# A change to a kernel

A Trainium2 kernel in raw Bass. Each change is traced through the code before it is run; then its result is given, and at the end why.

## The inputs

The reference program's inputs, by name, type and shape:

~~~text
x: float32 [8, 56, 56, 256]
L0_conv_qkv_w: float32 [768, 256]
L0_conv_qkv_b: float32 [768]
L0_conv_lepe_w: float32 [256, 1, 3, 3]
L0_conv_lepe_b: float32 [256]
L0_conv_out_w: float32 [256, 256]
L0_conv_out_b: float32 [256]
L1_conv_wg: float32 [3, 3, 256]
L1_conv_wg1: float32 [3, 3, 256]
L1_conv_g_gamma: float32 [256]
L1_conv_g_beta: float32 [256]
L1_conv_g_mean: float32 [256]
L1_conv_g_var: float32 [256]
L1_conv_g1_gamma: float32 [256]
L1_conv_g1_beta: float32 [256]
L1_conv_g1_mean: float32 [256]
L1_conv_g1_var: float32 [256]
L1_conv_out_gamma: float32 [256]
L1_conv_out_beta: float32 [256]
L1_conv_out_mean: float32 [256]
L1_conv_out_var: float32 [256]
L2_conv_w_qkv: float32 [256, 768]
L2_conv_b_qkv: float32 [768]
L2_conv_w_g1: float32 [256, 64]
L2_conv_b_g1: float32 [64]
L2_conv_w_g2: float32 [64, 2]
L2_conv_b_g2: float32 [2]
L2_conv_dw_kernel: float32 [3, 3, 1, 256]
L2_conv_dw_bias: float32 [256]
L2_conv_w_proj: float32 [256, 256]
L2_conv_b_proj: float32 [256]
L3_conv_w: float32 [3, 3, 256, 256]
~~~

## The kernel

This version passes the check below. Parts that the changes do not touch are left out, as marked.

~~~python
from contextlib import ExitStack
import numpy as np
import concourse.bass as bass
from concourse import mybir
ALU = mybir.AluOpType
ACT = mybir.ActivationFunctionType
AX = mybir.AxisListType
F32 = mybir.dt.float32
BF16 = mybir.dt.bfloat16
F16 = mybir.dt.float16
U32 = mybir.dt.uint32
SP, POOL = mybir.EngineType.SP, mybir.EngineType.Pool
P = 128
H = W = 56
C = 256
N = H * W
PW = W + 2
PN = (H + 2) * PW
TAPS = 9
CHUNK = 448
CHUNKS = N // CHUNK
TOK = 112
R0, S0 = 7, 8
REG0, TOK0 = R0 * R0, S0 * S0
TOPK = 4
HD = 32
TILES = 4
KEYS0 = TOPK * TOK0
KEPT = KEYS0 // 8
VS = 4
LAPS = (REG0 - 1) // (2 * VS)
SECOND_HALF = {1: range(0, 3), 2: range(3, 6), 3: range(6, 9)}
FIRST_HALF = {4: range(0, 2), 5: range(2, 4), 6: range(4, 6), 7: range(6, 8), 8: range(8, 9)}
REMOVED = -1.0e30
SCALE0 = float(C) ** -0.5
ORDER = (4, 5, 0, 1, 2, 3)
VECTOR = (4, 5, 3)
R2, S2 = 8, 7
# ... lines 39 to 44 left out
DT = 0.2
STEPS = 5
BN_EPS = 0.001
# ... lines 48 to 51 left out
    def __init__(self, sem, per, credit=0):
        self.sem, self.per, self.credit = sem, per, credit
    def at(self, img, k):
        return self.sem, img * self.per + (k + self.credit)
def build_blocks(nc, x, w0_qkv, b0_qkv, w0_lepe, b0_lepe, w0_out, b0_out,
# ... lines 57 to 59 left out
    B = x.shape[0]
    with ExitStack() as ctx:
        stages = []
        def sb(name, shape, dt=F32):
            return ctx.enter_context(nc.sbuf_tensor(name, shape, dt))
        def dram(name, shape, dt=F32):
            return nc.dram_tensor(name, shape, dt, kind="Internal").ap()
        def stage(name, per, credit=0):
            stages.append(Stage(ctx.enter_context(nc.semaphore(name)), per, credit))
            return stages[-1]
# ... lines 70 to 78 left out
        bank = ctx.enter_context(nc.psum_tensor("bank", [P, 8, 512], F32))
        res = sb("res", [P, 2, N])
# ... lines 81 to 88 left out
        mat = sb("mat", [P, 6, P])
# ... lines 90 to 92 left out
        bg2s = sb("bg2s", [1, 2 + REG2])
        posd_s = sb("posd_s", [REG2, 3, REG2])
        diag_g1 = sb("diag_g1", [P, TAPS, 2, P])
        bias0 = sb("bias0", [P, 3, 2])
        bias2 = sb("bias2", [P, 3, 2])
        small = sb("small", [P, 64])
        lepe_w = sb("lepe_w", [P, 2, TAPS])
        dw2_w = sb("dw2_w", [P, 2, TAPS])
        g_w = sb("g_w", [P, 2, TAPS])
        g1_w = sb("g1_w", [P, 2, TAPS])
        bns = sb("bns", [P, 2, 12])
        bnc = sb("bnc", [P, 3, 2, 2])
        stats = sb("stats", [P, 2, CHUNKS, 6])
        mv = sb("mv", [P, 2, 2])
        ms = sb("ms", [P, 2, 2])
        grp = sb("grp", [P, 2, 2])
        gm = sb("gm", [P, 8])
        SC = 13056
        scratch = sb("scratch", [P, SC])
        ident = mat[:, 0, :]
        lepe_b, out0_b = small[:, 0:2], small[:, 2:4]
        dw2_b, proj_b = small[:, 4:6], small[:, 6:8]
        top = [0]
        def carve(n, **shape):
            assert top[0] + n <= SC, (top[0], n)
            v = scratch[:, top[0]:top[0] + n]
            top[0] += n
            return v
        top[0] = 0
        tok = carve(2 * 4 * C).rearrange("p (s k c) -> p s k c", s=2, k=4)
        top[0] = 0
        qks_flat = carve(2 * R0 * 2 * TOK0)
        qks = [qks_flat[:, 0:2 * R * 2 * T].rearrange("p (k w a t) -> p k w a t", k=2, w=R, a=2) for R, T in ((R0, TOK0), (R2, TOK2))]
        vrow = carve(2 * CHUNK).rearrange("p (a n) -> p a n", a=2)
        vtk = carve(R2 * C).rearrange("p (w c) -> p w c", w=R2)
        pool_flat, mean_flat, qkr_flat = carve(2 * H * R2), carve(2 * REG2), carve(4 * REG2)
        pool_a = [pool_flat[:, 0:2 * H * R].rearrange("p (q y w) -> p q y w", q=2, y=H) for R in (R0, R2)]
        pool_m = [mean_flat[:, 0:2 * R * R].rearrange("p (q r) -> p q r", q=2) for R in (R0, R2)]
        qkr = [qkr_flat[:, 0:4 * R * R].rearrange("p (k a r) -> p k a r", k=2, a=2) for R in (R0, R2)]
        aff = carve(REG2)
        v8 = carve(8)
        i8 = carve(8).bitcast(U32)
        idx_row = carve(REG2 * TOPK).bitcast(U32)
# ... lines 136 to 183 left out
        diff_y = scratch[:, 0:2 * ROWS1 * PW].rearrange("p (q y x) -> p q y x", q=2, x=PW)
        V2A = VOFF2 + REG2 * VW2 + 16
        def v2_view(a, shift):
            o = a * V2A + VOFF2 + shift
            return vpad[:, o:o + REG2 * VW2].rearrange("p (w y x) -> p w y x", y=8, x=8)
        VP0 = vpad[:, 0:2 * PN].rearrange("p (a y x) -> p a y x", a=2, y=H + 2)
        passed = ctx.enter_context(nc.semaphore("passed"))
        const_in = stage("const_in", 0)
        wraw_in = stage("wraw_in", 0)
        w_turned = stage("w_turned", 0)
        w_copied = stage("w_copied", 0)
        zeroed = stage("zeroed", 0)
        x_in = [stage(f"x_in{s}", 16 * (4 - s)) for s in range(2)]
        x_turned = stage("x_turned", 2 * CHUNKS)
        x_evac_a = stage("x_evac_a", CHUNKS)
        x_evac_v = stage("x_evac_v", CHUNKS)
        gn_ms = stage("gn_ms", LAYERS)
        gn_grp = stage("gn_grp", LAYERS)
        gn_var = stage("gn_var", LAYERS)
        gn_sqrt = stage("gn_sqrt", LAYERS)
        gn_coef = stage("gn_coef", LAYERS)
        xn_a = stage("xn_a", LAYERS)
        xn_v = stage("xn_v", LAYERS)
        res_done = stage("res_done", LAYERS, 1)
        bn_sqrt = stage("bn_sqrt", 0)
# ... lines 209 to 236 left out
        NR = (R0, R2)
# ... lines 238 to 254 left out
        NT = REG0 * TILES
        scored = stage("scored", NT)
        s_copied = stage("s_copied", NT, 4)
        topk_step = ctx.enter_context(nc.semaphore("topk_step"))
# ... lines 259 to 283 left out
        NP2 = REG2 // 2
# ... lines 285 to 293 left out
        out2_evac = stage("out2_evac", NP2, 2)
        w3_half = stage("w3_half", 0)
        w3_made = stage("w3_made", 0)
        part_made = [stage(f"part_made{k}", 2) for k in range(3)]
        rest_made = stage("rest_made", 2)
        c3_mm = stage("c3_mm", CHUNKS)
        c3_added = stage("c3_added", 2 * CHUNKS, 3)
        diag_made = [stage(f"diag_made{k}", 1) for k in range(4)]
        om_mm = [stage(f"om_mm{l}", 2 * NR[l]) for l in range(2)]
        om_evac = [stage(f"om_evac{l}", 2 * NR[l], 4) for l in range(2)]
        om_added = [stage(f"om_added{l}", 2 * NR[l], 4) for l in range(2)]
        y_turned = stage("y_turned", 2 * CHUNKS)
        y_evac = stage("y_evac", 2 * CHUNKS)
        y_out = [stage(f"y_out{s}", 16 * (4 - s)) for s in range(2)]
        wraw = xnp[:, :, :, :].rearrange("p q y x -> p (q y x)")
        w0raw = wraw[:, 0:6 * C].rearrange("p (m c) -> p m c", m=6)
        o0raw = wraw[:, 6 * C:8 * C].rearrange("p (m c) -> p m c", m=2)
        BLK = (S0 * S0 * R0, S2 * S2 * R2)
        SS, RR = (S0, S2), (R0, R2)
        def region_view(img3, l, row):
            s = SS[l]
            return img3[:, bass.ds(row * s, s), :].rearrange("p y (w x) -> p w y x", x=s)
        CREDITS = [st for st in stages if st.credit]
        CONSTS = 16 * (7 + 9 + 10)
        block = ctx.enter_context(nc.Block())
        def sp_project(sp, img, l):
            R, T = RR[l], (TOK0, TOK2)[l]
            qd, kd, vd = ((q_dram, k_dram, v_dram), (q2_dram, k2_dram, v2_dram))[l]
            with sp.Fori(0, R) as i:
                sp.wait_ge(*qk_evac_a[l].at(img, 3 * i + 3))
                sp.sem_inc(passed, 1)
                sp.wait_ge(*qkv_evac_v[l].at(img, 3 * i + 3))
                sp.dma_start(qd[:, bass.ds(i * R, R)], qks[l][:, 0]).then_inc(qk_out[l].sem, 16)
                sp.dma_start(kd[:, bass.ds(i * R, R)], qks[l][:, 1]).then_inc(qk_out[l].sem, 16)
                sp.wait_ge(*vtk_evac[l].at(img, 4 * i + 4))
                sp.dma_start(vd[bass.ds(i * R, R)].rearrange("w t c -> t w c"), vtk[0:T, 0:R]).then_inc(v_out[l].sem, 16)
            idd = (idx0_dram, idx2_dram)[l]
            sp.wait_ge(*idx_found[l].at(img, 1))
            sp.dma_start(idd[:, :], i8[0:R * R, 0:TOPK]).then_inc(idx_out[l].sem, 16)
            sp.wait_ge(*idx_out[l].at(img, 16))
            sp.dma_start(idx_row[0:1, 0:R * R * TOPK], idd.rearrange("(o r) t -> o (r t)", o=1)).then_inc(idx_in[l].sem, 16)
            sp.wait_ge(*idx_in[l].at(img, 16))
            sp.wait_ge(*qk_out[l].at(img, 32 * R))
            sp.wait_ge(*v_out[l].at(img, 16 * R))
        def numbers(engine, at, n, limit):
            return nc.values_load_multi_w_load_instructions(idx_row[0:1, bass.ds(at, n)], engines=(engine,), min_val=0, max_val=limit - 1)[1]
        def sp_gather0(sp, img):
            def gather(r, s, v, wait, wait_v):
                ids = numbers(SP, r * TOPK, TOPK, REG0)
                if wait:
                    sp.wait_ge(*scored.at(img, (r - 1) * TILES))
                sp.dma_start(qg[:, s], q_dram[:, bass.ds(r, 1)].rearrange("p r a t -> p (r a) t")).then_inc(kq_in[s].sem, 16)
                for t in range(TOPK):
                    sp.dma_start(kg[:, s, t], k_dram[:, bass.ds(ids[t], 1)].rearrange("p r a t -> p (r a) t")).then_inc(kq_in[s].sem, 16)
                if wait_v:
                    sp.wait_ge(*pv_done.at(img, r - VS + 1))
                for t in range(TOPK):
                    sp.dma_start(vg[64 * (t % 2):64 * (t % 2) + 64, v, t // 2], v_dram[bass.ds(ids[t], 1)].rearrange("r t c -> (r t) c")).then_inc(v_in[v].sem, 16)
            sp.sem_inc(passed, 1)
            for r in range(VS):
                gather(r, r % 2, r, r >= 2, False)
            with sp.Fori(1, REG0 // VS) as i:
                for v in range(VS):
                    gather(VS * i + v, v % 2, v, True, True)
            gather(REG0 - 1, 0, 0, True, True)
        def sp_gather2(sp, img):
            sp.wait_ge(*gwt_done.at(img, 1))
            sp.dma_start(gw_dram, gwt[0:REG2, :]).then_inc(gw_out.sem, 16)
            sp.wait_ge(*gw_out.at(img, 16))
            for i in range(2):
                sp.dma_start(gws[64 * i:64 * i + 64], gw_dram.rearrange("(o w i) t -> i o w t", i=2, o=1)[i].to_broadcast([64, NP2, TOPK])).then_inc(gw_in.sem, 16)
            sp.wait_ge(*q2_zeroed.at(img, 1))
            def gather(u, s, wait):
                sp.sem_inc(passed, 1)
                ids = numbers(SP, 2 * u * TOPK, 2 * TOPK, REG2)
                if wait:
                    sp.wait_ge(*scored2.at(img, u - 1))
                sp.dma_start(q2g[:, s, :, :, 0:TOK2].rearrange("p i a t -> p (i a) t"), q2_dram[:, bass.ds(2 * u, 2)].rearrange("p r a t -> p (r a) t")).then_inc(kq2_in[s].sem, 16)
                for i in range(2):
                    for t in range(TOPK):
                        sp.dma_start(k2g[:, s, i, t], k2_dram[:, bass.ds(ids[i * TOPK + t], 1)].rearrange("p r a t -> p (r a) t")).then_inc(kq2_in[s].sem, 16)
            gather(0, 0, False)
            gather(1, 1, False)
            with sp.Fori(1, NP2 // 2) as n:
                gather(2 * n, 0, True)
                gather(2 * n + 1, 1, True)
        def pool_gather2(pool, img):
            def gather(u, s, wait):
# ... lines 382 to 384 left out
                for i in range(2):
                    for t in range(TOPK):
                        pool.dma_start(v2g[TOK2 * (t % 2):TOK2 * (t % 2) + TOK2, s, i, t // 2],
                                     v2_dram[bass.ds(ids[i * TOPK + t], 1)].rearrange("r t c -> (r t) c")).then_inc(v2_in[s].sem, 16)
            pool.wait_ge(*v_out[1].at(img, 16 * R2))
            pool.wait_ge(*idx_in[1].at(img, 16))
            pool.sem_inc(passed, 1)
# ... lines 392 to 396 left out
        def sp_store(sp, img):
            for g in range(CHUNKS):
                s = g % 2
                sp.wait_ge(*y_evac.at(img, 2 * g + 2))
                sp.dma_start(out[img, 8 * g:8 * g + 8].rearrange("(k y) x c -> (y x) k c", k=4), tok[0:TOK, s]).then_inc(y_out[s].sem, 16)
            sp.wait_ge(*y_out[0].at(img, 64))
            sp.sem_inc(passed, 1)
            sp.wait_ge(*y_out[1].at(img, 48))
            sp.sem_inc(passed, 1)
        def pe_gn(pe, img, n):
            pe.wait_ge(*gn_ms.at(img, n + 1))
            pe.matmul(bank[:, 7, 0:4], lhsT=mat[:, 1, :], rhs=ms[:, :, :].rearrange("p q s -> p (q s)"), start=True, stop=True).then_inc(gn_grp.sem, 1)
            pe.wait_ge(*xn_a.at(img, n + 1))
            pe.wait_ge(*xn_v.at(img, n + 1))
        def weight(l, q, kind, a):
            return w0t[:, q, kind, a, :] if l == 0 else w2s[:, q, kind * C + a * P:kind * C + (a + 1) * P]
        def pe_project(pe, img, l):
            R, T, n = RR[l], (TOK0, TOK2)[l], BLK[l]
            pe.wait_ge(*pooled[l].at(img, 1))
            for kind in range(2):
                for a in range(2):
                    o = (2 * kind + a) * 64
                    for q in range(2):
                        m = pe.matmul(bank[:, 6, o:o + R * R], lhsT=weight(l, q, kind, a), rhs=pool_m[l][:, q, :], start=q == 0, stop=q == 1)
            m.then_inc(qkr_mm[l].sem, 1)
            pe.wait_ge(*qkr_evac[l].at(img, 1))
            for a in range(2):
                m = pe.matmul(bank[0:R * R, 7, 0:R * R], lhsT=qkr[l][:, 0, a], rhs=qkr[l][:, 1, a], start=a == 0, stop=a == 1)
            m.then_inc(aff_mm[l].sem, 1)
            if l == 1:
                for a in range(2):
                    m = pe.matmul(bank[0:REG2, 5, 0:REG2], lhsT=wg1s[:, a, :], rhs=qkr[1][:, 0, a], start=a == 0, stop=a == 1)
                m.then_inc(hid_mm.sem, 1)
                pe.wait_ge(*hid_relu.at(img, 1))
                pe.sem_inc(passed, 1)
                pe.matmul(bank[0:REG2, 4, 0:2], lhsT=hid[0:REG2, :], rhs=wg2s[:, 0:2], start=True, stop=False)
                pe.matmul(bank[0:REG2, 4, 0:2], lhsT=bg2s[:, 2:2 + REG2], rhs=bg2s[:, 0:2], start=False, stop=True).then_inc(gate_mm.sem, 1)
                pe.wait_ge(*gwt_done.at(img, 1))
                pe.sem_inc(passed, 1)
            pe.wait_ge(*idx_found[l].at(img, 1))
            pe.sem_inc(passed, 1)
            with pe.Fori(0, R) as i:
                for n_, m in enumerate(ORDER):
                    kind, a = m // 2, m % 2
                    if m < 3:
                        pe.wait_ge(*qk_evac_a[l].at(img, 3 * i + m - 2))
                    else:
                        pe.wait_ge(*qkv_evac_v[l].at(img, 3 * i + VECTOR.index(m) - 2))
                    for q in range(2):
                        mm = pe.matmul(bank[:, m, 0:n], lhsT=weight(l, q, kind, a),
                                       rhs=region_view(xnp[:, q, 1:H + 1, 1:W + 1], l, i), start=q == 0, stop=q == 1)
                    mm.then_inc(qkv_mm[l].sem, 1)
                pe.wait_ge(*qkv_evac_v[l].at(img, 3 * i + 2))
                for u in range(4):
                    pe.wait_ge(*vtk_evac[l].at(img, 4 * i + u - 1))
                    pe.sem_inc(passed, 1)
                    for w in range(2 * u, min(2 * u + 2, R)):
                        for a in range(2):
                            t = pe.transpose(bank[0:T, 6 + u % 2, (w % 2) * C + a * P:(w % 2) * C + (a + 1) * P],
                                             vrow[:, a, w * T:(w + 1) * T], ident)
                    t.then_inc(v_turned[l].sem, 1)
        def pe_attend0(pe, img):
            def score(r, s, j):
                pe.wait_ge(*s_copied.at(img, r * TILES + j - 3))
                for a in range(2):
                    m = pe.matmul(bank[64 * a:64 * a + 64, j, 0:KEYS0], lhsT=qg[32 * j:32 * j + 32, s, a, :],
                                  rhs=kg[32 * j:32 * j + 32, s, :, a, :], start=True, stop=True)
                m.then_inc(scored.sem, 1)
# ... lines 465 to 481 left out
            def turn_out(r):
                pe.wait_ge(*o_norm.at(img, r + 1))
                pe.wait_ge(*lepe_evac.at(img, 2 * (r // R0) + 2))
                pe.sem_inc(passed, 1)
                pe.matmul(bank[:, 4, 2 * P:3 * P], lhsT=ident, rhs=att[:, :, bass.ds(r * TOK0, TOK0)], start=True, stop=False)
                pe.matmul(bank[:, 4, 2 * P:3 * P], lhsT=osb[:, :, :].rearrange("p j d -> p (j d)"), rhs=ident, start=False, stop=True).then_inc(o_turned.sem, 1)
            def lepe(row, a, taps, wait=True):
# ... lines 489 to 493 left out
                if taps[-1] == TAPS - 1:
                    m.then_inc(lepe_mm.sem, 1)
            def region(r, v, nth_next, nth, first=False, second=False, last=False, ahead=None):
                s = v % 2
                if not first:
# ... lines 499 to 521 left out
            pe.wait_ge(*diag_made[0].at(img, 1))
            pe.wait_ge(*v_padded[0].at(img, R0))
            pe.wait_ge(*vtk_evac[0].at(img, 4 * R0))
            pe.sem_inc(passed, 1)
# ... lines 526 to 559 left out
            def piece(i, n):
                if n == 2:
                    pe.wait_ge(*ax_evac.at(img, 2 * i + 2))
                conv(i, n // 2, n % 2)
# ... lines 564 to 647 left out
        def pe_store(pe, img):
            pe.wait_ge(*res_done.at(img, LAYERS))
            for g in range(CHUNKS):
                for k2 in range(2):
                    b = 4 + (2 * g + k2) % 4
                    if g >= 2:
                        pe.wait_ge(*y_evac.at(img, 2 * g + k2 - 3))
                    for k in range(2):
                        for q in range(2):
# ... lines 657 to 659 left out
        def act_gn(act, img, n):
            act.wait_ge(*gn_var.at(img, n + 1))
            act.activation(gm[:, 2:3], gm[:, 1:2], ACT.Sqrt).then_inc(gn_sqrt.sem, 1)
            act.wait_ge(*gn_coef.at(img, n + 1))
            act.activation(xnp[:, 1, 1:H + 1, 1:W + 1], res[:, 1, :].rearrange("p (y x) -> p y x", x=W), ACT.Identity,
                           bias=gm[:, 4:5], scale=gm[:, 3:4]).then_inc(xn_a.sem, 1)
# ... lines 666 to 694 left out
        def act_attend2(act, img):
            def exp(u, s):
                act.wait_ge(*logit2.at(img, u + 1))
                act.wait_ge(*weighted2.at(img, u - 1))
                act.activation(e2[:, s], lg2[:, s], ACT.Exp, bias=max2[:, s:s + 1], scale=SCALE2, accum_out=z2[:, s:s + 1]).then_inc(exped2.sem, 1)
            def pair(u, s, last=False):
# ... lines 701 to 705 left out
                for a in range(2):
                    m = act.activation(att[:, a, bass.ds(u * HK2, HK2)], bank[:, 4 + s, 2 * a * TOK2:2 * (a + 1) * TOK2], ACT.Identity,
                                       bias=dw2_b[:, a:a + 1])
                m.then_inc(out2_evac.sem, 1)
            act.wait_ge(*v_padded[1].at(img, R2))
            act.wait_ge(*qk_out[1].at(img, 32 * R2))
            act.wait_ge(*v_out[1].at(img, 16 * R2))
            exp(0, 0)
            with act.Fori(0, NP2 // 2 - 1) as n:
# ... lines 715 to 718 left out
        def act_layer3(act, img):
            for q in range(2):
                act.activation(parts[0][:, q], xnp[:, q], ACT.Copy).then_inc(part_made[0].sem, 1)
            for q in range(2):
                act.wait_ge(*rest_made.at(img, q + 1))
                act.activation(parts[1][:, q], xnp[:, q], ACT.Copy).then_inc(part_made[1].sem, 1)
        def act_attend0(act, img):
            def copy(r, s, j):
                act.wait_ge(*scored.at(img, r * TILES + j + 1))
                act.activation(sc_sb[:, s, j, :], bank[:, j, 0:KEYS0], ACT.Copy, scale=SCALE0).then_inc(s_copied.sem, 1)
# ... lines 729 to 734 left out
            def evac(r, j):
                act.wait_ge(*p_turned.at(img, r * TILES + j + 1))
                act.activation(pt[:, j % 2], bank[:, 4, 0:2 * P].rearrange("p (c n) -> p c n", c=2), ACT.Copy).then_inc(pt_evac.sem, 1)
            def out_evac(r):
                act.wait_ge(*o_turned.at(img, r + 1))
                act.activation(att[:, :, bass.ds(r * TOK0, TOK0)], bank[:, 4, 2 * P:3 * P].rearrange("p (a t) -> p a t", a=2), ACT.Copy).then_inc(o_evac.sem, 1)
            def evac_lepe(row, a):
                act.wait_ge(*lepe_mm.at(img, 2 * row + a + 1))
                act.activation(att[:, a, bass.ds(row * BLK[0], BLK[0])], bank[:, 7, 0:BLK[0]], ACT.Identity, bias=lepe_b[:, a:a + 1]).then_inc(lepe_evac.sem, 1)
            def region(r, s, first=False, second=False, last=False):
                if not first:
# ... lines 746 to 748 left out
                for j in range(TILES):
# ... lines 750 to 753 left out
                    if j > 0:
                        evac(r, j - 1)
            act.wait_ge(*v_padded[0].at(img, R0))
            act.wait_ge(*qk_out[0].at(img, 32 * R0))
            act.wait_ge(*v_out[0].at(img, 16 * R0))
            evac_lepe(0, 0)
            for j in range(TILES):
# ... lines 761 to 797 left out
            def rows(i):
                return xnp[:, :, bass.ds(i * ROWS1 + 1, ROWS1), 1:W + 1]
            def finish(i):
                act.wait_ge(*h_ready.at(img, STEPS * i + STEPS))
                for q in range(2):
                    m = act.activation(acc[:, q], hB[:, q], ACT.Relu, bias=bnc[:, 2, q, 1:2], scale=bnc[:, 2, q, 0:1])
                m.then_inc(y1_ready.sem, 1)
# ... lines 805 to 832 left out
            with act.Fori(1, CH1 - 1) as i:
                chunk(i)
            chunk(CH1 - 1, last=True)
            finish(CH1 - 1)
        def act_store(act, img):
            for g in range(CHUNKS):
                for k2 in range(2):
                    act.wait_ge(*y_turned.at(img, 2 * g + k2 + 1))
                    if g >= 2 and k2 == 0:
                        act.wait_ge(*y_out[g % 2].at(img, 16 * (g // 2)))
                    act.activation(tok[0:TOK, g % 2, 2 * k2:2 * k2 + 2].rearrange("p k (c q) -> p k q c", q=2),
                                   bank[0:TOK, 4 + (2 * g + k2) % 4, :].rearrange("p (k q c) -> p k q c", k=2, q=2), ACT.Copy).then_inc(y_evac.sem, 1)
        def dve_gn(dve, img, n, eps):
            for q in range(2):
                for g in range(CHUNKS):
                    dve.bn_stats(stats[:, q, g, :], res[:, q, g * CHUNK:(g + 1) * CHUNK])
            dve.drain()
            for q in range(2):
                dve.bn_aggr(mv[:, q, :], stats[:, q].rearrange("p g s -> p (g s)"))
            dve.drain()
            dve.tensor_copy(ms[:, :, 0], mv[:, :, 0])
            dve.tensor_tensor(ms[:, :, 1], mv[:, :, 0], mv[:, :, 0], ALU.mult)
            dve.drain()
            dve.tensor_tensor(ms[:, :, 1], ms[:, :, 1], mv[:, :, 1], ALU.add)
            dve.drain().then_inc(gn_ms.sem, 1)
            dve.wait_ge(*gn_grp.at(img, n + 1))
            dve.tensor_copy(grp[:, :, :], bank[:, 7, 0:4].rearrange("p (q s) -> p q s", q=2))
            dve.drain()
            dve.tensor_tensor(gm[:, 0:2], grp[:, 0, :], grp[:, 1, :], ALU.add)
            dve.drain()
            dve.tensor_tensor(gm[:, 5:6], gm[:, 0:1], gm[:, 0:1], ALU.mult)
            dve.drain()
            dve.tensor_tensor(gm[:, 1:2], gm[:, 1:2], gm[:, 5:6], ALU.subtract)
            dve.drain()
            dve.tensor_scalar(gm[:, 1:2], gm[:, 1:2], 0.0, eps, ALU.max, ALU.add)
            dve.drain().then_inc(gn_var.sem, 1)
            dve.wait_ge(*gn_sqrt.at(img, n + 1))
            dve.reciprocal(gm[:, 3:4], gm[:, 2:3])
            dve.drain()
            dve.tensor_scalar(gm[:, 4:5], gm[:, 0:1], gm[:, 3:4], -1.0, ALU.mult, ALU.mult)
            dve.drain().then_inc(gn_coef.sem, 1)
            dve.tensor_scalar(xnp[:, 0, 1:H + 1, 1:W + 1], res[:, 0, :].rearrange("p (y x) -> p y x", x=W),
                              gm[:, 3:4], gm[:, 4:5], ALU.mult, ALU.add).then_inc(xn_v.sem, 1)
            dve.wait_ge(*xn_v.at(img, n + 1))
            dve.wait_ge(*xn_a.at(img, n + 1))
            dve.sem_inc(passed, 1)
        def dve_diag(dve, k, w, dst=None):
            d = diag if dst is None else dst
            for t in range(TAPS):
                for a in range(2):
                    dve.tensor_scalar(d[:, t, a, :], ident, w[:, a, t:t + 1], None, ALU.mult)
            dve.drain().then_inc(diag_made[k].sem, 1)
        def dve_project(dve, img, l):
            R, T, n, s = RR[l], (TOK0, TOK2)[l], BLK[l], SS[l]
            for q in range(2):
                dve.tensor_reduce(pool_a[l][:, q], xnp[:, q, 1:H + 1, 1:W + 1].rearrange("p y (w x) -> p y w x", x=s), AX.X, ALU.add)
            dve.drain()
            pa, pm = pool_a[l], pool_m[l]
            for q in range(2):
                dve.tensor_reduce(pm[:, q].rearrange("p (v w) -> p v w", v=R), pa[:, q].rearrange("p (v y) w -> p v w y", y=s), AX.X, ALU.add)
            dve.drain()
            dve.tensor_scalar(pm, pm, 1.0 / (s * s), None, ALU.mult)
            dve.drain().then_inc(pooled[l].sem, 1)
            dve.wait_ge(*qkr_mm[l].at(img, 1))
            bias = (bias0, bias2)[l]
            for kind in range(2):
                for a in range(2):
                    o = (2 * kind + a) * 64
                    dve.tensor_scalar(qkr[l][:, kind, a], bank[:, 6, o:o + R * R], bias[:, kind, a:a + 1], None, ALU.add)
            dve.drain().then_inc(qkr_evac[l].sem, 1)
            dve.wait_ge(*aff_mm[l].at(img, 1))
            dve.tensor_scalar(aff[0:R * R, 0:R * R], bank[0:R * R, 7, 0:R * R], (1.0, SCALE2)[l], None, ALU.mult)
            dve.drain()
            dve.max(v8[0:R * R], aff[0:R * R, 0:R * R])
            dve.drain()
            dve.max_index(i8[0:R * R], v8[0:R * R], aff[0:R * R, 0:R * R])
            dve.drain().then_inc(idx_found[l].sem, 1)
            if l == 1:
                dve_gate(dve, img)
            with dve.Fori(0, R) as i:
                for m in VECTOR:
                    kind, a = m // 2, m % 2
                    dve.wait_ge(*qkv_mm[l].at(img, 6 * i + ORDER.index(m) + 1))
                    if kind == 1:
                        dve.wait_ge(*qk_out[l].at(img, 32 * i))
                        dst = qks[l][:, 1, :, a, :]
                    else:
                        if m == 4:
                            dve.wait_ge(*v_padded[l].at(img, i))
                            dve.wait_ge(*v_turned[l].at(img, 4 * i))
                        dst = vrow[:, a, 0:n].rearrange("p (w t) -> p w t", w=R)
                    dve.tensor_scalar(dst, bank[:, m, 0:n].rearrange("p (w t) -> p w t", w=R), bias[:, kind, a:a + 1], None, ALU.add).then_inc(qkv_evac_v[l].sem, 1)
        def dve_gate(dve, img):
            g = sig[0:REG2]
# ... lines 927 to 962 left out
        def dve_attend2(dve, img):
            def gw(u):
                return gws[:, bass.ds(u, 1), :].rearrange("p u t -> p (u t)").unsqueeze(2).to_broadcast([P, TOPK, TOK2])
            v3 = lambda a: a.rearrange("p (t n) -> p t n", t=TOPK)
            def logits(u, s):
                dve.wait_ge(*scored2.at(img, u + 1))
                dve.wait_ge(*exped2.at(img, u - 1))
                dve.tensor_tensor(v3(lg2[:, s]), v3(bank[:, s, 0:KEYS2]), gw(u), ALU.mult)
                dve.drain()
                dve.reduce_max(max2[:, s:s + 1], lg2[:, s], AX.X)
                dve.drain()
                dve.tensor_scalar(max2[:, s:s + 1], max2[:, s:s + 1], -SCALE2, None, ALU.mult).then_inc(logit2.sem, 1)
            def weights(u, s):
                dve.wait_ge(*exped2.at(img, u + 1))
                dve.reciprocal(rz2[:, s:s + 1], z2[:, s:s + 1])
                dve.drain()
                dve.wait_ge(*turned2.at(img, u - 1))
                dve.scalar_tensor_tensor(v3(w2p[:, s]), v3(e2[:, s]), rz2[:, s:s + 1], gw(u), ALU.mult, ALU.mult).then_inc(weighted2.sem, 1)
            dve.wait_ge(*v_padded[1].at(img, R2))
            dve.wait_ge(*qk_out[1].at(img, 32 * R2))
            dve.wait_ge(*v_out[1].at(img, 16 * R2))
            dve.wait_ge(*gw_in.at(img, 32))
            logits(0, 0)
            with dve.Fori(0, NP2 // 2 - 1) as n:
                logits(2 * n + 1, 1)
                weights(2 * n, 0)
                logits(2 * n + 2, 0)
                weights(2 * n + 1, 1)
            logits(NP2 - 1, 1)
            weights(NP2 - 2, 0)
            weights(NP2 - 1, 1)
        def dve_layer3(dve, img):
            for q in range(2):
                dve.wait_ge(*part_made[0].at(img, q + 1))
                dve.tensor_tensor(xnp[:, q], xnp[:, q], parts[0][:, q], ALU.subtract)
                dve.drain().then_inc(rest_made.sem, 1)
            for q in range(2):
                dve.wait_ge(*part_made[1].at(img, q + 1))
                dve.tensor_tensor(parts[2][:, q], xnp[:, q], parts[1][:, q], ALU.subtract)
                dve.drain().then_inc(part_made[2].sem, 1)
            def chunk(g, b):
                dve.wait_ge(*c3_mm.at(img, g + 1))
                for o in range(2):
                    r = res[:, o, bass.ds(g * CHUNK, CHUNK)]
                    dve.tensor_tensor(r, r, bank[:, b + o, 0:CHUNK], ALU.add).then_inc(c3_added.sem, 1)
            with dve.Fori(0, CHUNKS // 2) as i:
                chunk(2 * i, 0)
                chunk(2 * i + 1, 2)
            chunk(CHUNKS - 1, 0)
            dve.drain().then_inc(res_done.sem, 1)
        def dve_attend0(dve, img):
            def pair(r, s, h):
                j0 = 2 * h
                dve.wait_ge(*s_copied.at(img, r * TILES + j0 + 2))
                dve.wait_ge(*exped.at(img, (r - 1) * TILES + j0 + 2))
                dve.sem_inc(passed, 1)
                n = 0
                for k in range(4):
                    for j in (j0, j0 + 1):
                        src = sc_sb[:, s, j] if k == 0 else rem[:, j]
                        if k > 0:
                            dve.wait_ge(topk_step, n - 1)
                        dve.max(best[:, s, j, 8 * k:8 * k + 8], src).then_inc(topk_step, 1)
                        n += 1
                    for j in (j0, j0 + 1):
                        src = sc_sb[:, s, j] if k == 0 else rem[:, j]
                        dve.wait_ge(topk_step, n - 1)
                        ins = dve.match_replace(rem[:, j], best[:, s, j, 8 * k:8 * k + 8], src, REMOVED)
                        ins.then_inc(topk_step, 1)
                        n += 1
                dve.tensor_scalar(nmax[:, s, j0:j0 + 2], best[:, s, j0:j0 + 2, 0], -1.0, None, ALU.mult).then_inc(topped.sem, 2)
                dve.wait_ge(topk_step, n)
                dve.sem_clear(topk_step)
            def norm(r, s):
                dve.wait_ge(*exped.at(img, (r + 1) * TILES))
                dve.reciprocal(rz[:, s], zsum[:, s])
                dve.drain()
                dve.wait_ge(*pv_done.at(img, r + 1))
                dve.wait_ge(*o_turned.at(img, r))
                dve.tensor_tensor(osb[:, :, :], bank[:, 5 + s, 0:P].rearrange("p (j d) -> p j d", j=TILES),
                                  rz[:, s].unsqueeze(2).to_broadcast([P, TILES, HD]), ALU.mult).then_inc(o_norm.sem, 1)
            def region(r, s, first=False):
                pair(r, s, 0)
                pair(r, s, 1)
                if not first:
                    norm(r - 1, 1 - s)
            dve.wait_ge(*v_padded[0].at(img, R0))
            dve.wait_ge(*qk_out[0].at(img, 32 * R0))
            dve.wait_ge(*v_out[0].at(img, 16 * R0))
            region(0, 0, first=True)
            with dve.Fori(0, 24) as i:
                region(2 * i + 1, 1)
                region(2 * i + 2, 0)
            norm(48, 0)
        def dve_output(dve, img, l):
            R, n, s = RR[l], BLK[l], SS[l]
            with dve.Fori(0, R) as i:
                for q in range(2):
                    dve.wait_ge(*om_evac[l].at(img, 2 * i + q + 1))
                    v = region_view(res[:, q, :].rearrange("p (y x) -> p y x", x=W), l, i)
                    dve.tensor_tensor(v, v, otmp[:, 0, q, 0:n].rearrange("p (w y x) -> p w y x", w=R, y=s), ALU.add).then_inc(om_added[l].sem, 1)
            dve.drain().then_inc(res_done.sem, 1)
        def tt(eng, out_, a, b, op):
            eng.tensor_tensor(out_, a, b, op)
            eng.drain()
        def dve_bn(dve):
            dve.tensor_scalar(bns[:, :, 3:12:4], bns[:, :, 3:12:4], BN_EPS, None, ALU.add)
            dve.drain().then_inc(bn_var.sem, 1)
            dve.wait_ge(bn_sqrt.sem, 1)
            dve.reciprocal(bns[:, :, 3:12:4], bns[:, :, 3:12:4])
            dve.drain()
            for n in range(3):
                k = 4 * n
                tt(dve, bnc[:, n, :, 0:1], bns[:, :, k:k + 1], bns[:, :, k + 3:k + 4], ALU.mult)
# ... lines 1077 to 1092 left out
            def banks(b):
                return bank[:, b:b + 2, 0:E1 // 2]
            def halves(a):
                return a.rearrange("p (h n) -> p h n", h=2)
            def stt(out_, a, scalar, b, op0, op1):
                dve.scalar_tensor_tensor(out_, a, scalar, b, op0, op1)
                dve.drain()
# ... lines 1100 to 1108 left out
            def join(i):
                dve.wait_ge(*y1_ready.at(img, i + 1))
                r = res[:, :, bass.ds(i * E1, E1)]
                dve.tensor_tensor(r, r, acc, ALU.add)
# ... lines 1113 to 1180 left out
        def pool_attend0(pool, img):
            with pool.Fori(0, REG0) as r:
                for j in range(TILES):
                    pool.wait_ge(*exped.at(img, r * TILES + j + 1))
                    pool.tensor_tensor(ee[:, j, :], ee[:, j, :], er[:, j, :], ALU.subtract).then_inc(kept.sem, 1)
# ... lines 1186 to 1236 left out
        def _(sp):
            def const(dst, src):
                sp.dma_start(dst, src).then_inc(const_in.sem, 16)
            const(mat[:, :, :], mats)
            for kind in range(3):
                for a in range(2):
                    for j in range(4):
                        o = kind * C + 64 * j + 32 * a
                        sp.dma_start(w0raw[32 * j:32 * j + 32, 2 * kind + a, :], w0_qkv[o:o + 32, :]).then_inc(wraw_in.sem, 16)
                        sp.dma_start(bias0[32 * j:32 * j + 32, kind, a:a + 1], b0_qkv[o:o + 32].rearrange("(p o) -> p o", o=1)).then_inc(wraw_in.sem, 16)
            for q in range(2):
                for a in range(2):
                    sp.dma_start(o0raw[:, q, a * P:(a + 1) * P].rearrange("p (j d) -> p j d", j=4),
                                 w0_out.rearrange("(p q) (j a d) -> p q a j d", q=2, j=4, a=2)[:, q, a]).then_inc(wraw_in.sem, 16)
            for a in range(2):
                for j in range(4):
                    o = 64 * j + 32 * a
                    sp.dma_start(lepe_w[32 * j:32 * j + 32, a, :], w0_lepe[o:o + 32].rearrange("c i y x -> c (i y x)")).then_inc(wraw_in.sem, 16)
                    sp.dma_start(small[32 * j:32 * j + 32, a:a + 1], b0_lepe[o:o + 32].rearrange("(p o) -> p o", o=1)).then_inc(wraw_in.sem, 16)
            sp.dma_start(small[:, 2:4], b0_out.rearrange("(p q) -> p q", q=2)).then_inc(wraw_in.sem, 16)
            sp.dma_start(w2s[:, :, :], w2_qkv.rearrange("(p q) o -> p q o", q=2)).then_inc(const_in.sem, 16)
            sp.dma_start(p2s[:, :, :], w2_proj.rearrange("(a p) o -> p a o", a=2)).then_inc(const_in.sem, 16)
            sp.dma_start(wg1s[:, :, :], w2_g1.rearrange("(a p) h -> p a h", a=2)).then_inc(const_in.sem, 16)
            sp.dma_start(wg2s[:, 0:2], w2_g2).then_inc(const_in.sem, 16)
            sp.dma_start(wg2s[:, 2:3], b2_g1.rearrange("(p o) -> p o", o=1)).then_inc(const_in.sem, 16)
            sp.dma_start(bg2s[:, 0:2], b2_g2.rearrange("(o g) -> o g", o=1)).then_inc(const_in.sem, 16)
            sp.dma_start(posd_s[:, :, :], posd).then_inc(const_in.sem, 16)
            sp.dma_start(small[:, 6:8], b2_proj.rearrange("(p q) -> p q", q=2)).then_inc(const_in.sem, 16)
            sp.dma_start(w3raw.rearrange("p (t q f) -> p t q f", t=TAPS, q=2), w3.rearrange("y x (p q) f -> p (y x) q f", q=2)).then_inc(const_in.sem, 16)
            with nc.allow_non_contiguous_dma("parameters of single channels"):
                for a in range(2):
                    for kind in range(3):
                        sp.dma_start(bias2[:, kind, a:a + 1], b2_qkv.rearrange("(k a p o) -> k a p o", k=3, a=2, o=1)[kind, a]).then_inc(const_in.sem, 16)
                    sp.dma_start(dw2_w[:, a, :], w2_dw.rearrange("y x o (a p) -> a p (o y x)", a=2)[a]).then_inc(const_in.sem, 16)
                    sp.dma_start(small[:, 4 + a:5 + a], b2_dw.rearrange("(a p o) -> a p o", a=2, o=1)[a]).then_inc(const_in.sem, 16)
                for w, src in ((g_w, w1_g), (g1_w, w1_g1)):
                    for q in range(2):
                        sp.dma_start(w[:, q, :], src.rearrange("y x (p q) -> q p (y x)", q=2)[q]).then_inc(const_in.sem, 16)
                for q in range(2):
                    sp.dma_start(bns[:, q, :], bn1.rearrange("n (p q) -> q p n", q=2)[q]).then_inc(const_in.sem, 16)
            with sp.Fori(0, B) as img:
                sp.wait_ge(zeroed.sem, 1)
                sp.wait_ge(w3_made.sem, 1)
                for g in range(CHUNKS):
                    s = g % 2
                    if g >= 2:
                        sp.wait_ge(*x_turned.at(img, 2 * (g - 1)))
                    sp.dma_start(tok[0:TOK, s], x[img, 8 * g:8 * g + 8].rearrange("(k y) x c -> (y x) k c", k=4)).then_inc(x_in[s].sem, 16)
                sp_project(sp, img, 0)
                sp_gather0(sp, img)
                if LAYERS > 2:
                    sp.sem_inc(passed, 1)
                    sp_project(sp, img, 1)
                    sp_gather2(sp, img)
                sp_store(sp, img)
        @block.tensor
        def _(pe):
            pe.wait_ge(const_in.sem, CONSTS)
            pe.wait_ge(wraw_in.sem, 16 * (48 + 4 + 16 + 1))
            for m in range(6):
                for q in range(2):
                    t = pe.transpose(bank[:, m, q * P:(q + 1) * P], w0raw[:, m, q::2], ident)
            for q in range(2):
                for a in range(2):
                    t = pe.transpose(bank[:, 6 + q, a * P:(a + 1) * P], o0raw[:, q, a * P:(a + 1) * P], ident)
            t.then_inc(w_turned.sem, 1)
            pe.wait_ge(w_copied.sem, 1)
            with pe.Fori(0, B) as img:
                pe.wait_ge(zeroed.sem, 1)
                for g in range(CHUNKS):
                    pe.wait_ge(*x_in[g % 2].at(img, 16 * (g // 2 + 1)))
                    for q in range(2):
                        b = (2 * g + q) % 8
                        if g >= 4:
                            pe.wait_ge(*(x_evac_a, x_evac_v)[q].at(img, g - 3))
                        for k in range(4):
                            t = pe.transpose(bank[:, b, k * TOK:(k + 1) * TOK], tok[0:TOK, g % 2, k, q::2], mat[0:TOK, 0, 0:TOK])
                        t.then_inc(x_turned.sem, 1)
                pe_gn(pe, img, 0)
                pe_project(pe, img, 0)
                pe_attend0(pe, img)
                pe_output(pe, img, 0)
                if LAYERS > 1:
                    pe_gn(pe, img, 1)
                    pe_layer1(pe, img)
                if LAYERS > 2:
                    pe_gn(pe, img, 2)
                    pe_project(pe, img, 1)
                    pe_attend2(pe, img)
                    pe_output(pe, img, 1)
                if LAYERS > 3:
                    pe_gn(pe, img, 3)
                    pe_layer3(pe, img)
                pe_store(pe, img)
        @block.scalar
        def _(act):
            act.wait_ge(bn_var.sem, 1)
            act.activation(bns[:, :, 3:12:4], bns[:, :, 3:12:4], ACT.Sqrt).then_inc(bn_sqrt.sem, 1)
            act.wait_ge(bn_ready.sem, 1)
            act.wait_ge(w3_half.sem, 1)
            act.activation(w3s[:, :, :, :].rearrange("p t q f -> p (t q f)"), w3raw, ACT.Sign).then_inc(w3_made.sem, 1)
            with act.Fori(0, B) as img:
                for g in range(CHUNKS):
                    act.wait_ge(*x_turned.at(img, 2 * g + 1))
                    act.activation(res[:, 0, g * CHUNK:(g + 1) * CHUNK], bank[:, (2 * g) % 8, 0:CHUNK], ACT.Copy).then_inc(x_evac_a.sem, 1)
                act_gn(act, img, 0)
                act_project(act, img, 0)
                act_attend0(act, img)
                act_output(act, img, 0)
                if LAYERS > 1:
                    act_gn(act, img, 1)
                    act_layer1(act, img)
                if LAYERS > 2:
                    act_gn(act, img, 2)
                    act_project(act, img, 1)
                    act_attend2(act, img)
                    act_output(act, img, 1)
                if LAYERS > 3:
                    act_gn(act, img, 3)
                    act.wait_ge(*xn_v.at(img, 4))
                    act.wait_ge(*xn_a.at(img, 4))
                    act_layer3(act, img)
                act_store(act, img)
        @block.vector
        def _(dve):
            dve.wait_ge(w_turned.sem, 1)
            for m in range(6):
                dve.tensor_copy(w0t[:, :, m // 2, m % 2, :], bank[:, m, 0:2 * P].rearrange("p (q n) -> p q n", q=2))
            for q in range(2):
                dve.tensor_copy(o0t[:, :, q, :], bank[:, 6 + q, 0:2 * P].rearrange("p (a n) -> p a n", a=2))
            dve.drain()
            dve.memset(xnp[:, :, :, :], 0.0)
            dve.drain().then_inc(w_copied.sem, 1)
            dve.drain().then_inc(zeroed.sem, 1)
            dve.wait_ge(const_in.sem, CONSTS)
            dve_bn(dve)
            dve.tensor_copy(w3half, w3raw)
            dve.drain()
            dve.tensor_copy(w3raw, w3half)
            dve.drain()
            dve.tensor_scalar(w3raw, w3raw, -1.0, 1.0, ALU.max, ALU.min)
            dve.memset(bg2s[:, 2:2 + REG2], 1.0)
            dve.drain().then_inc(w3_half.sem, 1)
            dve.wait_ge(w3_made.sem, 1)
            with dve.Fori(0, B) as img:
                for g in range(CHUNKS):
                    dve.wait_ge(*x_turned.at(img, 2 * g + 2))
                    dve.tensor_copy(res[:, 1, g * CHUNK:(g + 1) * CHUNK], bank[:, (2 * g + 1) % 8, 0:CHUNK]).then_inc(x_evac_v.sem, 1)
                dve.drain()
                dve.wait_ge(*x_evac_a.at(img, CHUNKS))
                dve_gn(dve, img, 0, 1e-5)
                dve_diag(dve, 0, lepe_w)
                dve_project(dve, img, 0)
                dve_attend0(dve, img)
                if LAYERS > 1:
                    dve_diag(dve, 1, g_w)
                    dve_diag(dve, 2, g1_w, diag_g1)
                dve_output(dve, img, 0)
                if LAYERS > 1:
                    dve_gn(dve, img, 1, 1e-5)
                    dve.wait_ge(*mirrored.at(img, 1))
                    dve.sem_inc(passed, 1)
                    dve_layer1(dve, img)
                if LAYERS > 2:
                    dve_gn(dve, img, 2, 1e-5)
                    dve_diag(dve, 3, dw2_w)
                    dve_project(dve, img, 1)
                    dve_attend2(dve, img)
                    dve_output(dve, img, 1)
                if LAYERS > 3:
                    dve_gn(dve, img, 3, 1e-5)
                    dve_layer3(dve, img)
        @block.gpsimd
        def _(pool):
            for st in CREDITS:
                pool.sem_inc(st.sem, st.credit)
            with pool.Fori(0, B) as img:
                pool.wait_ge(*res_done.at(img, 0))
                pool.sem_inc(passed, 1)
                pool.memset(vpad[:, :], 0.0)
                pool.drain()
                pool_project(pool, img, 0)
                pool_attend0(pool, img)
                if LAYERS > 1:
                    pool_layer1(pool, img)
                if LAYERS > 2:
                    pool.wait_ge(*res_done.at(img, 2))
                    pool.sem_inc(passed, 1)
                    pool.memset(vpad[:, :], 0.0)
                    pool.drain()
                    pool_project(pool, img, 1)
                    pool_gather2(pool, img)
_BN1 = [f"L1_conv_{n}_{k}" for n in ("g", "g1", "out") for k in ("gamma", "beta", "mean", "var")]
_INS = ["x", "L0_conv_qkv_w", "L0_conv_qkv_b", "L0_conv_lepe_w", "L0_conv_lepe_b", "L0_conv_out_w", "L0_conv_out_b",
# ... lines 1431 to 1447 left out
def kernel(LAYERS=4, **inputs):
# ... lines 1449 to 1454 left out
    ap = {n: nc.dram_tensor(f"in_{n}", a.shape, mybir.dt.from_np(a.dtype), kind="ExternalInput").ap() for n, a in arrays.items()}
    out = nc.dram_tensor("out_x", arrays["x"].shape, F32, kind="ExternalOutput").ap()
# ... lines 1457 to 1461 left out
~~~

## The check

Each version is built for the chip and then run in the instruction-level simulator with its race detector on. The run must end, and the outputs must be finite and agree with the reference within bounds. A version can fail by a data race, a semaphore race, a deadlock, NaN or inf, wrong values, a read of memory that it has not written, or a refusal by the build. The simulator fills memory that was never written with NaN and refuses most reads of bytes that still belong to an earlier tile.

## Change 1, to the kernel above

~~~diff
--- before.py
+++ after.py
@@ -102,7 +102,7 @@
         g1_w = sb("g1_w", [P, 2, TAPS])
         bns = sb("bns", [P, 2, 12])
         bnc = sb("bnc", [P, 3, 2, 2])
-        stats = sb("stats", [P, 2, CHUNKS, 6])
+        stats = sb("stats", [P, 2, R2, 6])
         mv = sb("mv", [P, 2, 2])
         ms = sb("ms", [P, 2, 2])
         grp = sb("grp", [P, 2, 2])
@@ -120,6 +120,7 @@
             return v
         top[0] = 0
         tok = carve(2 * 4 * C).rearrange("p (s k c) -> p s k c", s=2, k=4)
+        tok_in = carve(CHUNKS * 4 * C).rearrange("p (s k c) -> p s k c", s=CHUNKS, k=4)
         top[0] = 0
         qks_flat = carve(2 * R0 * 2 * TOK0)
         qks = [qks_flat[:, 0:2 * R * 2 * T].rearrange("p (k w a t) -> p k w a t", k=2, w=R, a=2) for R, T in ((R0, TOK0), (R2, TOK2))]
@@ -193,7 +194,7 @@
         w_turned = stage("w_turned", 0)
         w_copied = stage("w_copied", 0)
         zeroed = stage("zeroed", 0)
-        x_in = [stage(f"x_in{s}", 16 * (4 - s)) for s in range(2)]
+        x_in = [stage(f"x_in{g}", 16) for g in range(CHUNKS)]
         x_turned = stage("x_turned", 2 * CHUNKS)
         x_evac_a = stage("x_evac_a", CHUNKS)
         x_evac_v = stage("x_evac_v", CHUNKS)
@@ -842,13 +843,15 @@
                         act.wait_ge(*y_out[g % 2].at(img, 16 * (g // 2)))
                     act.activation(tok[0:TOK, g % 2, 2 * k2:2 * k2 + 2].rearrange("p k (c q) -> p k q c", q=2),
                                    bank[0:TOK, 4 + (2 * g + k2) % 4, :].rearrange("p (k q c) -> p k q c", k=2, q=2), ACT.Copy).then_inc(y_evac.sem, 1)
-        def dve_gn(dve, img, n, eps):
+        def dve_gn(dve, img, n, eps, pieces=None):
+            if pieces is None:
+                pieces = CHUNKS
+                for q in range(2):
+                    for g in range(CHUNKS):
+                        dve.bn_stats(stats[:, q, g, :], res[:, q, g * CHUNK:(g + 1) * CHUNK])
+            dve.drain()
             for q in range(2):
-                for g in range(CHUNKS):
-                    dve.bn_stats(stats[:, q, g, :], res[:, q, g * CHUNK:(g + 1) * CHUNK])
-            dve.drain()
-            for q in range(2):
-                dve.bn_aggr(mv[:, q, :], stats[:, q].rearrange("p g s -> p (g s)"))
+                dve.bn_aggr(mv[:, q, :], stats[:, q, 0:pieces].rearrange("p g s -> p (g s)"))
             dve.drain()
             dve.tensor_copy(ms[:, :, 0], mv[:, :, 0])
             dve.tensor_tensor(ms[:, :, 1], mv[:, :, 0], mv[:, :, 0], ALU.mult)
@@ -1061,6 +1064,8 @@
                     dve.wait_ge(*om_evac[l].at(img, 2 * i + q + 1))
                     v = region_view(res[:, q, :].rearrange("p (y x) -> p y x", x=W), l, i)
                     dve.tensor_tensor(v, v, otmp[:, 0, q, 0:n].rearrange("p (w y x) -> p w y x", w=R, y=s), ALU.add).then_inc(om_added[l].sem, 1)
+                    dve.drain()
+                    dve.bn_stats(stats[:, q, bass.ds(i, 1), :].rearrange("p o s -> p (o s)"), res[:, q, bass.ds(i * n, n)])
             dve.drain().then_inc(res_done.sem, 1)
         def tt(eng, out_, a, b, op):
             eng.tensor_tensor(out_, a, b, op)
@@ -1274,21 +1279,24 @@
                         sp.dma_start(w[:, q, :], src.rearrange("y x (p q) -> q p (y x)", q=2)[q]).then_inc(const_in.sem, 16)
                 for q in range(2):
                     sp.dma_start(bns[:, q, :], bn1.rearrange("n (p q) -> q p n", q=2)[q]).then_inc(const_in.sem, 16)
+            def load(img):
+                for g in range(CHUNKS):
+                    sp.dma_start(tok_in[0:TOK, g], x[img, 8 * g:8 * g + 8].rearrange("(k y) x c -> (y x) k c", k=4)).then_inc(x_in[g].sem, 16)
+            sp.wait_ge(w3_made.sem, 1)
+            load(0)
             with sp.Fori(0, B) as img:
-                sp.wait_ge(zeroed.sem, 1)
-                sp.wait_ge(w3_made.sem, 1)
-                for g in range(CHUNKS):
-                    s = g % 2
-                    if g >= 2:
-                        sp.wait_ge(*x_turned.at(img, 2 * (g - 1)))
-                    sp.dma_start(tok[0:TOK, s], x[img, 8 * g:8 * g + 8].rearrange("(k y) x c -> (y x) k c", k=4)).then_inc(x_in[s].sem, 16)
                 sp_project(sp, img, 0)
                 sp_gather0(sp, img)
                 if LAYERS > 2:
                     sp.sem_inc(passed, 1)
                     sp_project(sp, img, 1)
                     sp_gather2(sp, img)
+                    sp.wait_ge(*out2_evac.at(img, NP2))
+                    sp.sem_inc(passed, 1)
+                load((img + 1) % B)
                 sp_store(sp, img)
+            for g in range(CHUNKS):
+                sp.wait_ge(x_in[g].sem, 16 * (B + 1))
         @block.tensor
         def _(pe):
             pe.wait_ge(const_in.sem, CONSTS)
@@ -1304,13 +1312,13 @@
             with pe.Fori(0, B) as img:
                 pe.wait_ge(zeroed.sem, 1)
                 for g in range(CHUNKS):
-                    pe.wait_ge(*x_in[g % 2].at(img, 16 * (g // 2 + 1)))
+                    pe.wait_ge(*x_in[g].at(img, 16))
                     for q in range(2):
                         b = (2 * g + q) % 8
                         if g >= 4:
                             pe.wait_ge(*(x_evac_a, x_evac_v)[q].at(img, g - 3))
                         for k in range(4):
-                            t = pe.transpose(bank[:, b, k * TOK:(k + 1) * TOK], tok[0:TOK, g % 2, k, q::2], mat[0:TOK, 0, 0:TOK])
+                            t = pe.transpose(bank[:, b, k * TOK:(k + 1) * TOK], tok_in[0:TOK, g, k, q::2], mat[0:TOK, 0, 0:TOK])
                         t.then_inc(x_turned.sem, 1)
                 pe_gn(pe, img, 0)
                 pe_project(pe, img, 0)
@@ -1382,9 +1390,12 @@
                 for g in range(CHUNKS):
                     dve.wait_ge(*x_turned.at(img, 2 * g + 2))
                     dve.tensor_copy(res[:, 1, g * CHUNK:(g + 1) * CHUNK], bank[:, (2 * g + 1) % 8, 0:CHUNK]).then_inc(x_evac_v.sem, 1)
-                dve.drain()
-                dve.wait_ge(*x_evac_a.at(img, CHUNKS))
-                dve_gn(dve, img, 0, 1e-5)
+                    dve.wait_ge(*x_evac_a.at(img, g + 1))
+                    dve.sem_inc(passed, 1)
+                    dve.drain()
+                    for q in range(2):
+                        dve.bn_stats(stats[:, q, g, :], res[:, q, g * CHUNK:(g + 1) * CHUNK])
+                dve_gn(dve, img, 0, 1e-5, pieces=CHUNKS)
                 dve_diag(dve, 0, lepe_w)
                 dve_project(dve, img, 0)
                 dve_attend0(dve, img)
@@ -1393,7 +1404,7 @@
                     dve_diag(dve, 2, g1_w, diag_g1)
                 dve_output(dve, img, 0)
                 if LAYERS > 1:
-                    dve_gn(dve, img, 1, 1e-5)
+                    dve_gn(dve, img, 1, 1e-5, pieces=R0)
                     dve.wait_ge(*mirrored.at(img, 1))
                     dve.sem_inc(passed, 1)
                     dve_layer1(dve, img)
@@ -1404,7 +1415,7 @@
                     dve_attend2(dve, img)
                     dve_output(dve, img, 1)
                 if LAYERS > 3:
-                    dve_gn(dve, img, 3, 1e-5)
+                    dve_gn(dve, img, 3, 1e-5, pieces=R2)
                     dve_layer3(dve, img)
         @block.gpsimd
         def _(pool):
~~~

### Trace

**Step 1. The hunks in order.**
- `stats` grows from 7 to R2 = 8 pieces per q.
- `tok_in` is carved after `tok`, with 7 slots of 1024 words, in `scratch`.
- `x_in` becomes seven stages of 16 per image, replacing two stages of 64 and 48.
- `dve_gn` takes `pieces`, and its own `bn_stats` loop becomes optional.
- `dve_output` gains a drain and a `bn_stats` per (i, q).
- SP loses its in-loop load together with the waits on `zeroed` and `x_turned`; the wait on `w3_made` moves before the loop. It gains `load(0)` before the loop, a wait on `out2_evac`, `load((img + 1) % B)` before `sp_store`, and tail waits.
- PE waits on `x_in[g]` and transposes from `tok_in`.
- DVE computes `bn_stats` inside the evacuation loop, after a wait on `x_evac_a`.
- Two later `dve_gn` calls pass R0 and R2.

**Step 2. Space and shapes.** `tok` takes words 0 to 2048 of scratch and `tok_in` takes 2048 to 9216, which is under SC = 13056, so the carve assertion holds. `scratch` itself does not grow; `stats` grows by 2·6·4 = 48 bytes. Slot g is `[0:TOK, g]`, 4 by 256, the same shape as the old destination.

**Step 3. Are the statistics the same set of elements?** In `dve_output` with l = 0, n = BLK[0] = 8·8·7 = 448, and row i covers image rows 8i to 8i+7, which is 8·56 = 448 elements from 448i. For l = 1, n = 7·7·8 = 392 and row i covers 7·56 = 392. Trips 0, 3 and 6 (l = 0) start at 0, 1344 and 2688; trip 7 (l = 1) starts at 2744 and ends at 3136 = N. Pieces 7 and 8 are both written in full before `stats[:, q, 0:pieces]` is read. The new `dve.drain()` stands between the add into `res` and the `bn_stats`, and `dve_gn` drains before `bn_aggr`. Layer n = 2 passes no `pieces`, so it recomputes 7. The values agree.

**Step 4. The evacuation loop on DVE.** At g, DVE writes `res[:, 1]` chunk g, waits for `x_evac_a.at(img, g + 1)`, drains, and reads both chunks. ACT's write of `res[:, 0]` carries that increment, so the read of q = 0 is ordered. The drain orders q = 1.

**Step 5. Counts of `x_in`.** `load(0)` brings each stage to 16. At img = 0 PE waits for 16; the load at the end of img = 0 brings 32, which is what img = 1 awaits. The tail waits for 16·(B + 1), matching B + 1 loads. Each wait is for the full total of all loads up to that image, so the counts are exact.

**Step 6. What does the load overwrite?** It writes words 2048 to 9216 of scratch. `out2_evac.at(img, NP2)` is (img + 1)·32 + 2, the credit plus every pair, so it comes after the last attention evacuation. Whether `otmp`, or `parts` or other layer-3 storage, lies in these words is in lines left out. That stays undecided. The dropped `zeroed` wait loses nothing, because DVE increments `zeroed` before `w3_half`, and `w3_made` follows that.

**Step 7. What did the removed position of the load order?** Previously SP ran `sp_store` to its end, including `sp.wait_ge(*y_evac.at(img, 2 * g + 2))` for g = 6, before it loaded the next image. PE's `x_in` wait at img + 1 therefore followed all 14 of ACT's `y_evac` increments. Now `load((img + 1) % B)` is issued before `sp_store`. Does anything else keep PE's next transposes behind ACT's reads of the store banks?

In `pe_store` the bank is `4 + (2 * g + k2) % 4`:
- g = 5: k2 = 0 uses bank 6, k2 = 1 uses bank 7.
- g = 6: k2 = 0 uses bank 4, k2 = 1 uses bank 5.

PE's last wait there is `y_evac.at(img, 2 * 6 + 1 - 3)`, that is 10. ACT evacuations 11 to 14, which read banks 6, 7, 4 and 5, are not awaited by PE.

PE then enters img + 1. It waits on `zeroed` (already 1) and on `x_in[0]`, whose DMA was issued before the stores. g = 0 writes banks 0 and 1, g = 1 banks 2 and 3, g = 2 banks 4 and 5, g = 3 banks 6 and 7. The guard `if g >= 4: pe.wait_ge(*(x_evac_a, x_evac_v)[q]...)` does not apply to these. So transposes into banks 4 to 7 have no ordering after ACT's `activation(tok..., bank[0:TOK, 4 + ...])` of evacuations 11 to 14.

`x_in[2]` and `x_in[3]` are SP DMA increments ordered only after `out2_evac`, far earlier. Nothing closes this. The Trainium skill's PSUM page says that hardware does not arbitrate a TensorE write against a ScalarE read in one bank and quadrant: it raises a collision error, and the reads come back wrong. PE has only a few short transposes between its last store transpose and bank 4, so overlap in time is likely as well.

**Step 8. The same lost order for `tok`.** ACT in `act_store` awaits `y_out` at g = 6 for slot 0 up to 48, and at g = 5 for slot 1 up to 32. The DMA of g = 5 (slot 1) and that of g = 6 (slot 0) are awaited only by SP in `sp_store`. In img + 1, DVE's first projection write (m = 4) goes to `vrow`, words 1792 to 2240, overlapping slot 1 (1024 to 2048). Its waits are on `qkv_mm`, `v_padded` and `v_turned`, and none leads back to those `y_out` increments in the printed lines. The old path through `x_in` is gone, so a second unordered pair exists, later and less tight in time.

**Step 9. Overwriting `tok_in` in the next image.** `qks`, `vrow` and `vtk` overlay `tok_in`, but DVE has awaited all 14 `x_turned` of that image before its writes, and PE projection work comes later in PE's program. The printed writers here are ordered.

**Step 10. Does it depend on B?** With B = 1 neither pair arises, since there is no second image. `kernel`'s lines that give B are partly left out. The loop over images, `(img + 1) % B` and the credit accounting per image point to more than one image.

**Step 11. Weighing.** Arithmetic, counts and statistics hold. The first fault to be met is at the start of the second image: PE transposes into PSUM banks 4 to 7 while ACT's last four evacuations of the first image are unordered with them. The `tok` reads by the store DMAs come next. Possible conflicts with unseen scratch buffers are only possibilities. The forecast is a data race, reported by the race detector.

Verdict before the run: it fails with a data race (chance of passing: 8 in 100).

### Result

The version failed with a data race.

~~~text
PsumBankConflict: PSUM bank conflict (core 0): PE WRITE(bank) and the earlier Activation READ(bank) both use PSUM bank 4, partitions 0-31, and nothing orders them: the earlier instruction is Activation instruction #1406 and engine PE is only synchronized with Activation instructions through #1403.
Prior Instruction I-9121 : ACT Activation wait:S[y_out0]>=R[Activation_tmp_9118] out=[dt.float32@scratch_set:[[13056, 112], [256, 2], [1, 2], [2, 128]]] in=[dt.float32@bank_set+2048:[[4096, 112], [1, 512]], 0, 1, 0] func=ActivationFunctionType.Copy  update:S[y_evac]++1
Current Instruction I-1780 :  PE Matmult wait:S[x_in2]>=R[PE_tmp_1759] out=[dt.float32@bank_set+2048:[[4096, 128], [1, 112]]] in=[dt.float32@mat_set:[[768, 112], [1, 112]], dt.float32@scratch_set+4096:[[13056, 112], [2, 128]]] start_tensor_calc=True stop_tensor_calc=True is_transpose=True tile_size=(128, 128) tile_position=(0, 0) 
~~~

## Trying a fix

Step 7 found this: current PE I-1780, waiting on `x_in2`, writes bank 4; prior ACT I-9121 reads it before incrementing `y_evac`. PE must carry all evacuations into the next image. Its waiting on both `y_out` totals also closes step 8's `tok` pair and retains the early load.

~~~diff
--- before.py
+++ after.py
@@ -1337,4 +1337,8 @@
                     pe_layer3(pe, img)
                 pe_store(pe, img)
+                pe.wait_ge(*y_out[0].at(img, 64))
+                pe.sem_inc(passed, 1)
+                pe.wait_ge(*y_out[1].at(img, 48))
+                pe.sem_inc(passed, 1)
         @block.scalar
         def _(act):
~~~

SP issues the last slot-0 store after `y_evac` 14, so the `y_out` total of 64 orders all ACT bank reads before PE continues; 48 completes slot 1. `x_turned` passes both to DVE and ACT. The totals match four and three stores, and SP never waits for PE's next image there, so no cycle arises. The remaining risk is the early load overwriting layer-2 output or layer-3 storage whose placement is left out. Chance of passing: 77 in 100.

The patched version passed the check.

The run confirms that the patch cures the reported fault, in the check only; it was not run on a chip. Step 8's `tok` pair was never reported, so its mending is not tested alone. The early load stays. PE's next transposes no longer overlap the last stores: the banks alone need only `y_evac` 14, while `tok` needs the `y_out` totals, though only before its later writers. The forecast's doubt about left-out storage raised no fault.

## Why change 1 failed

The rule comes from the message and the Trainium skill's PSUM page: a TensorE write meeting a ScalarE read in one bank and quadrant is not arbitrated, raises an error and mostly corrupts the read. Before the change, SP loaded the next image only after `y_evac` 14 and both `y_out` totals, so PE's `x_in` wait carried that order. A chip would be harmed whenever the two overlap (not run).

The trace in hindsight. The forecast of a data race was right. Step 7 decided it: the last PE wait of 10 leaves evacuations 11 to 14 open, and bank 4 is the first of theirs that PE reaches.

False: step 7's "only a few short transposes"; g = 0 and g = 1 put 16 there (2 groups, 2 q, 4 k). False: step 9's "`qks`, `vrow` and `vtk` overlay `tok_in`"; `qks_flat` ends at word 1792, while `tok_in` starts at 2048. Neither touches the finding.

Step 10's guess of more than one image is settled by the result. Step 8's `tok` pair was not reported; the patched version covers it with the two `y_out` waits on PE. Steps 6 and 8 rested partly on left-out lines; step 6's doubt about unseen scratch users raised no fault in the patched version's run.

To carry over. When a load is moved ahead of a store to prefetch, list every wait that its old place gave other engines for free, such as PSUM banks and staging buffers still being drained at the loop's wrap, and check that each has another wait.
